# How GPSIMD forms the high float32r part of the streamed expert weights in both feed-forward layers

A Trainium2 kernel in raw Bass, reviewed for correctness before it was run.

## The reference

~~~python
import numpy as np
import jax
import jax.numpy as jnp
def _softmax(x, axis=-1):
    return jax.nn.softmax(x, axis=axis)
def _gelu(x):
    return jax.nn.gelu(x, approximate=True)
def _silu(x):
    return jax.nn.silu(x)
def _sigmoid(x):
    return jax.nn.sigmoid(x)
def _layernorm(x, axis=-1, eps=1e-05):
    m = jnp.mean(x, axis=axis, keepdims=True)
    v = jnp.var(x, axis=axis, keepdims=True)
    return (x - m) / jnp.sqrt(v + eps)
def _scatter_add(tgt, idx, src, axis=0):
    return tgt.at[idx].add(src)
def _segment_sum(src, seg, n):
    return jax.ops.segment_sum(src, seg, n)
kernel_name = 'mk_xattn_ffn_d2_seqx_r8_b34d01'
def setup_inputs(seed: int=0):
    np.random.seed(seed)
    _w = jnp.asarray
    def _rec_inputs():
        import jax
        import jax.numpy as jnp
        _rk = jax.random.key(seed)
        x = -0.0001033 + 0.9999 * jax.random.normal(jax.random.fold_in(_rk, 1), (2, 512, 128), jnp.float32)
        _lenS = 512 - jax.random.randint(jax.random.fold_in(_rk, 7), (2,), 0, max(1, 512 // 4) + 1, jnp.int32)
        _lenS2 = 77 - jax.random.randint(jax.random.fold_in(_rk, 8), (2,), 0, max(1, 77 // 4) + 1, jnp.int32)
        _ctx_1024P = jax.random.normal(jax.random.fold_in(_rk, 11), (2, 16, 128), jnp.float32)
        _ctx_1024c = jax.random.dirichlet(jax.random.fold_in(_rk, 511), 0.3 * jnp.ones((16,), jnp.float32), (2, 77))
        _ctx_1024t = jnp.einsum('bsk,bkd->bsd', _ctx_1024c, _ctx_1024P)
        _ctx_1024t = _ctx_1024t * jax.lax.rsqrt(jnp.mean(jnp.square(_ctx_1024t)) + 1e-12) * 0.953939
        ctx_1024 = -0.000292821 + 1.00034 * (_ctx_1024t + 0.3 * jax.random.normal(jax.random.fold_in(_rk, 611), (2, 77, 128), jnp.float32))
        return (x, ctx_1024)
    x, ctx_1024 = _rec_inputs()
    def _L0_xattn_setup():
        import jax, jax.numpy as jnp
        import numpy as np
        from jax import lax
        B, T, F = (32, 128, 128)
        CONV_UNITS = 256
        SHORT_UNITS = 256
        RATE = 4
        key = jax.random.key(seed)
        k1, k2, k3 = jax.random.split(key, 3)
        inputs = jax.random.normal(k1, (B, T, F), dtype=jnp.float32)
        memory = jax.random.normal(k2, (B, CONV_UNITS + SHORT_UNITS, F), dtype=jnp.float32)
        conv_w = jax.random.normal(k3, (RATE, F, F), dtype=jnp.float32) * 0.02
        conv_b = jnp.zeros((F,), dtype=jnp.float32)
        return {'inputs': inputs, 'memory': memory, 'conv_w': conv_w, 'conv_b': conv_b, 'conv_units': CONV_UNITS, 'short_units': SHORT_UNITS, 'rate': RATE}
    _L0_xattn_all = _L0_xattn_setup()
    _L0_xattn_in = {k: v for k, v in _L0_xattn_all.items() if k in ('conv_w', 'conv_b')}
    del _L0_xattn_all
    def _L0_ffn_setup():
        import jax, jax.numpy as jnp
        import numpy as np
        B, T = (2, 256)
        D_MODEL, D_HIDDEN = (128, 256)
        N_EXPERTS, TOP_K = (8, 2)
        N_TOKENS = B * T
        CAPACITY = 2 * N_TOKENS * TOP_K // N_EXPERTS
        key = jax.random.key(seed)
        k_x, k_rw, k_w, k_v, k_o = jax.random.split(key, 5)
        x = jax.random.normal(k_x, (B, T, D_MODEL), jnp.float32)
        router_w = jax.random.normal(k_rw, (N_EXPERTS, D_MODEL), jnp.float32) * D_MODEL ** (-0.5)
        router_b = jnp.zeros((N_EXPERTS,), jnp.float32)
        W = jax.random.normal(k_w, (N_EXPERTS, D_MODEL, D_HIDDEN), jnp.float32) * D_MODEL ** (-0.5)
        V = jax.random.normal(k_v, (N_EXPERTS, D_MODEL, D_HIDDEN), jnp.float32) * D_MODEL ** (-0.5)
        W_out = jax.random.normal(k_o, (N_EXPERTS, D_HIDDEN, D_MODEL), jnp.float32) * D_HIDDEN ** (-0.5)
        return {'x': x, 'router_w': router_w, 'router_b': router_b, 'W': W, 'V': V, 'W_out': W_out}
    _L0_ffn_all = _L0_ffn_setup()
    _L0_ffn_in = {k: v for k, v in _L0_ffn_all.items() if k in ('router_w', 'router_b', 'W', 'V', 'W_out')}
    del _L0_ffn_all
    def _L1_xattn_setup():
        import jax, jax.numpy as jnp
        import numpy as np
        DIM = 128
        NUM_HEADS = 16
        HEAD_DIM = DIM // NUM_HEADS
        key = jax.random.key(seed)
        ks = jax.random.split(key, 11)
        B, N, C = (2, 256, DIM)
        s = 1.0 / np.sqrt(C)
        inp = {'q': jax.random.normal(ks[0], (B, N, C), jnp.float32), 'k': jax.random.normal(ks[1], (B, N, C), jnp.float32), 'v': jax.random.normal(ks[2], (B, N, C), jnp.float32), 'Wq': jax.random.normal(ks[3], (C, C), jnp.float32) * s, 'bq': jnp.zeros((C,), jnp.float32), 'Wk': jax.random.normal(ks[4], (C, C), jnp.float32) * s, 'bk': jnp.zeros((C,), jnp.float32), 'Wv': jax.random.normal(ks[5], (C, C), jnp.float32) * s, 'bv': jnp.zeros((C,), jnp.float32), 'Wo': jax.random.normal(ks[6], (C, C), jnp.float32) * s, 'bo': jnp.zeros((C,), jnp.float32)}
        return inp
    _L1_xattn_all = _L1_xattn_setup()
    _L1_xattn_in = {k: v for k, v in _L1_xattn_all.items() if k in ('Wq', 'bq', 'Wk', 'bk', 'Wv', 'bv', 'Wo', 'bo')}
    del _L1_xattn_all
    def _L1_ffn_setup():
        import jax, jax.numpy as jnp
        import numpy as np
        NUM_EXPERTS = 160
        TOP_K = 8
        ROUTED_SCALE = 2.5
        HIDDEN = 128
        INTER = 64
        key = jax.random.key(seed)
        ks = jax.random.split(key, 7)
        B, S = (1, 256)
        return {'hidden_states': jax.random.normal(ks[0], (B, S, HIDDEN), dtype=jnp.float32), 'router_w': jax.random.normal(ks[1], (NUM_EXPERTS, HIDDEN), dtype=jnp.float32) * 0.02, 'expert_bias': jnp.zeros((NUM_EXPERTS,), dtype=jnp.float32), 'w_gate': jax.random.normal(ks[2], (NUM_EXPERTS, INTER, HIDDEN), dtype=jnp.float32) * 0.02, 'w_down': jax.random.normal(ks[3], (NUM_EXPERTS, HIDDEN, INTER), dtype=jnp.float32) * 0.02, 'w_gate_shared': jax.random.normal(ks[4], (INTER, HIDDEN), dtype=jnp.float32) * 0.02, 'w_down_shared': jax.random.normal(ks[5], (HIDDEN, INTER), dtype=jnp.float32) * 0.02}
    _L1_ffn_all = _L1_ffn_setup()
    _L1_ffn_in = {k: v for k, v in _L1_ffn_all.items() if k in ('router_w', 'expert_bias', 'w_gate', 'w_down', 'w_gate_shared', 'w_down_shared')}
    del _L1_ffn_all
    return {'x': x, 'ctx_1024': ctx_1024, 'L0_xattn_conv_w': _L0_xattn_in['conv_w'], 'L0_xattn_conv_b': _L0_xattn_in['conv_b'], 'L0_ffn_router_w': _L0_ffn_in['router_w'], 'L0_ffn_router_b': _L0_ffn_in['router_b'], 'L0_ffn_W': _L0_ffn_in['W'], 'L0_ffn_V': _L0_ffn_in['V'], 'L0_ffn_W_out': _L0_ffn_in['W_out'], 'L1_xattn_Wq': _L1_xattn_in['Wq'], 'L1_xattn_bq': _L1_xattn_in['bq'], 'L1_xattn_Wk': _L1_xattn_in['Wk'], 'L1_xattn_bk': _L1_xattn_in['bk'], 'L1_xattn_Wv': _L1_xattn_in['Wv'], 'L1_xattn_bv': _L1_xattn_in['bv'], 'L1_xattn_Wo': _L1_xattn_in['Wo'], 'L1_xattn_bo': _L1_xattn_in['bo'], 'L1_ffn_router_w': _L1_ffn_in['router_w'], 'L1_ffn_expert_bias': _L1_ffn_in['expert_bias'], 'L1_ffn_w_gate': _L1_ffn_in['w_gate'], 'L1_ffn_w_down': _L1_ffn_in['w_down'], 'L1_ffn_w_gate_shared': _L1_ffn_in['w_gate_shared'], 'L1_ffn_w_down_shared': _L1_ffn_in['w_down_shared']}
def reference(x, ctx_1024, L0_xattn_conv_w, L0_xattn_conv_b, L0_ffn_router_w, L0_ffn_router_b, L0_ffn_W, L0_ffn_V, L0_ffn_W_out, L1_xattn_Wq, L1_xattn_bq, L1_xattn_Wk, L1_xattn_bk, L1_xattn_Wv, L1_xattn_bv, L1_xattn_Wo, L1_xattn_bo, L1_ffn_router_w, L1_ffn_expert_bias, L1_ffn_w_gate, L1_ffn_w_down, L1_ffn_w_gate_shared, L1_ffn_w_down_shared):
    import jax
    import jax.numpy as jnp
    def _L0_xattn_ref(inputs, memory, conv_w, conv_b, conv_units, short_units, rate):
        import jax, jax.numpy as jnp
        import numpy as np
        from jax import lax
        B, T, F = (32, 128, 128)
        CONV_UNITS = 256
        SHORT_UNITS = 256
        RATE = 4
        b, t, f = inputs.shape
        conv_mem = memory[:, :conv_units]
        short_mem = memory[:, -short_units:]
        old_memory = short_mem[:, :t]
        compression = lax.conv_general_dilated(old_memory, conv_w, window_strides=(rate,), padding='VALID', dimension_numbers=('NWC', 'WIO', 'NWC')) + conv_b
        tc = compression.shape[1]
        new_short = jnp.concatenate([short_mem[:, t:], inputs], axis=1)
        new_conv = jnp.concatenate([conv_mem[:, tc:], compression], axis=1)
        return jnp.concatenate([new_conv, new_short], axis=1)
    def _L0_ffn_ref(x, router_w, router_b, W, V, W_out):
        import jax, jax.numpy as jnp
        import numpy as np
        B, T = (2, 256)
        D_MODEL, D_HIDDEN = (128, 256)
        N_EXPERTS, TOP_K = (8, 2)
        N_TOKENS = B * T
        CAPACITY = 2 * N_TOKENS * TOP_K // N_EXPERTS
        Bq, Tq, D = x.shape
        N = Bq * Tq
        x_flat = x.reshape(N, D)
        router_logits = x_flat @ router_w.T + router_b
        top_vals, top_ids = jax.lax.top_k(router_logits, TOP_K)
        top_probs = jax.nn.softmax(top_vals, axis=-1)
        x_pad = jnp.concatenate([x_flat, jnp.zeros((1, D), x_flat.dtype)], axis=0)
        probs_pad = jnp.concatenate([top_probs, jnp.zeros((1, TOP_K), top_probs.dtype)], axis=0)
        out = jnp.zeros((N + 1, D), x_flat.dtype)
        for e in range(N_EXPERTS):
            tok, slot = jnp.nonzero(top_ids == e, size=CAPACITY, fill_value=(N, 0))
            w = probs_pad[tok, slot][:, None]
            xin = x_pad[tok]
            a = xin @ W[e]
            b = xin @ V[e]
            y = a * (b * jax.nn.sigmoid(b)) @ W_out[e]
            out = out.at[tok].add(y * w)
        return out[:N].reshape(Bq, Tq, D)
    def _L1_xattn_ref(q, k, v, Wq, bq, Wk, bk, Wv, bv, Wo, bo):
        import jax, jax.numpy as jnp
        import numpy as np
        DIM = 128
        NUM_HEADS = 16
        HEAD_DIM = DIM // NUM_HEADS
        B, Nq, C = q.shape
        Nkv = k.shape[1]
        H, D = (NUM_HEADS, HEAD_DIM)
        qh = (q @ Wq.T + bq).reshape(B, Nq, H, D).transpose(0, 2, 1, 3)
        kh = (k @ Wk.T + bk).reshape(B, Nkv, H, D).transpose(0, 2, 1, 3)
        vh = (v @ Wv.T + bv).reshape(B, Nkv, H, D).transpose(0, 2, 1, 3)
        scale = D ** (-0.5)
        attn = jax.nn.softmax(jnp.einsum('bhqd,bhkd->bhqk', qh, kh) * scale, axis=-1)
        out = jnp.einsum('bhqk,bhkd->bhqd', attn, vh)
        out = out.transpose(0, 2, 1, 3).reshape(B, Nq, C)
        return out @ Wo.T + bo
    def _L1_ffn_ref(hidden_states, router_w, expert_bias, w_gate, w_down, w_gate_shared, w_down_shared):
        import jax, jax.numpy as jnp
        import numpy as np
        NUM_EXPERTS = 160
        TOP_K = 8
        ROUTED_SCALE = 2.5
        HIDDEN = 128
        INTER = 64
        B, S, H = hidden_states.shape
        x = hidden_states.reshape(-1, H)
        T = x.shape[0]
        logits = x @ router_w.T + expert_bias[None, :]
        probs = jax.nn.sigmoid(logits)
        top_w, top_idx = jax.lax.top_k(probs, TOP_K)
        top_w = top_w / (jnp.sum(top_w, axis=-1, keepdims=True) + 1e-09)
        top_w = top_w * ROUTED_SCALE
        combine = jnp.zeros((T, NUM_EXPERTS), dtype=x.dtype)
        combine = combine.at[jnp.arange(T)[:, None], top_idx].set(top_w)
        h1 = jax.nn.silu(jnp.einsum('th,eih->eti', x, w_gate))
        h1w = h1 * combine.T[:, :, None]
        routed = jnp.einsum('eti,ehi->th', h1w, w_down)
        shared = jax.nn.silu(x @ w_gate_shared.T) @ w_down_shared.T
        return (routed + shared).reshape(B, S, H)
    x = x + _L0_xattn_ref(ctx_1024, _layernorm(x, axis=-1), L0_xattn_conv_w, L0_xattn_conv_b, 256, 256, 4)
    x = x + _L0_ffn_ref(_layernorm(x, axis=-1), L0_ffn_router_w, L0_ffn_router_b, L0_ffn_W, L0_ffn_V, L0_ffn_W_out)
    x = x + _L1_xattn_ref(_layernorm(x, axis=-1), ctx_1024, ctx_1024, L1_xattn_Wq, L1_xattn_bq, L1_xattn_Wk, L1_xattn_bk, L1_xattn_Wv, L1_xattn_bv, L1_xattn_Wo, L1_xattn_bo)
    x = x + _L1_ffn_ref(_layernorm(x, axis=-1), L1_ffn_router_w, L1_ffn_expert_bias, L1_ffn_w_gate, L1_ffn_w_down, L1_ffn_w_gate_shared, L1_ffn_w_down_shared)
    return x
_drawn_inputs = setup_inputs
def setup_inputs(seed=0):
    import zlib
    import numpy as np
    out = dict(_drawn_inputs(seed))
    spreads = {'L0_xattn_conv_b': (0.0, 0.423),
     'L0_ffn_router_b': (0.0, 0.1),
     'L1_xattn_bq': (0.0, 0.473),
     'L1_xattn_bk': (0.0, 0.8),
     'L1_xattn_bv': (0.0, 0.1),
     'L1_xattn_bo': (0.0, 0.1),
     'L1_ffn_expert_bias': (0.0, 0.8)}
    factors = {'L1_ffn_router_w': 5.717,
     'L1_ffn_w_gate': 5.446,
     'L1_ffn_w_down': 5.412,
     'L1_ffn_w_gate_shared': 4.811,
     'L1_ffn_w_down_shared': 4.705}
    for name, (base, spread) in spreads.items():
        noise = np.random.default_rng([zlib.crc32(name.encode()), seed]).standard_normal(out[name].shape)
        drawn = base * np.exp(spread * noise) if base else spread * noise
        out[name] = jnp.asarray(drawn.astype(out[name].dtype))
    for name, factor in factors.items():
        out[name] = (out[name] * factor).astype(out[name].dtype)
    return out
~~~

## The kernel before

This version passed the check below.

Parts that the change does not touch are left out, as marked.

~~~python
import concourse.bass as bass
from concourse import mybir
from contextlib import ExitStack
F32 = mybir.dt.float32
F32R = mybir.dt.float32r
BF16 = mybir.dt.bfloat16
ALU = mybir.AluOpType
ACT = mybir.ActivationFunctionType
AX = mybir.AxisListType
P = 128
B, T, C = 2, 512, 77
NT = B * T // P
HALF = 512
EPS = 1e-5
UNITS, RATE = 256, 4
NCONV = (C - RATE) // RATE + 1
CONV_ROWS = NCONV * RATE
E0, HID0, CAPACITY = 8, 256, 256
H, D = 16, 8
GROUPS, HG = 4, 4
STACK = 3 * HG * D
SCALE = D ** -0.5
E1, INTER, TOP, ROUTED_SCALE = 160, 64, 8, 2.5
KT = 4
EK = E1 // KT
ROUNDS1 = EK // 2
SIG_LOW, SIG_HIGH = -88.72, 17.33
SPLIT = {}
# ... lines 29 to 33 left out
NSPLIT = _at
IDENT, ULT, ONES, TRI, HMASK, HSEL = 0, P, 2 * P, 3 * P, 3 * P + 64, 3 * P + 68
NCONST = 3 * P + 84
RB0, BV, BO, EB = 0, E0, E0 + P, E0 + 2 * P
NROWS = E0 + 2 * P + E1
def build_program(nc, x, ctx, conv_w, conv_b, split_in, consts_in, rows_in, bqk_in, w0_in, sel0_in, w1_in, sel1_in, out):
    stack = ExitStack()
    with stack:
        def sb(name, shape, dt=F32):
            return stack.enter_context(nc.sbuf_tensor(name, shape, dt))
        def sem(name):
            return stack.enter_context(nc.semaphore(name))
# ... lines 46 to 59 left out
        par_lo = sb("par_lo", [P, NSPLIT], F32R)
        const = sb("const", [P, NCONST])
        ident_bf = sb("ident_bf", [P, P], BF16)
        rows = sb("rows", [P, NROWS])
# ... lines 64 to 83 left out
        parts1 = sb("parts1", [P, NT, KT, 3, EK], BF16)
        combT1 = sb("combT1", [3 * EK, KT, NT * P], BF16)
        k3 = sb("k3", [STACK, GROUPS, B, C])
        k3_part = sb("k3_part", [STACK, GROUPS, B, C], F32R)
        k_stack = sb("k_stack", [P, B, H, C], F32R)
        v_ones = sb("v_ones", [C, B, H, D + 1])
        q_stack = sb("q_stack", [P, GROUPS, NT * P], F32R)
        nmax = sb("nmax", [P, 2, H])
        nmax_pad = sb("nmax_pad", [P, 2, P])
        NE = 4
        exps = sb("exps", [C, NE, HALF])
        inv = sb("inv", [P, NT, H])
        onat = sb("onat", [P, NT, P])
        oT_hi = sb("oT_hi", [P, NT * P], F32R)
        oT_lo = sb("oT_lo", [P, NT * P], F32R)
        raw = [sb(f"raw{s}", [P, 1024]) for s in range(2)]
        w_hi = [sb(f"w_hi{s}", [P, 1024], F32R) for s in range(2)]
        w_lo = [sb(f"w_lo{s}", [P, 1024], F32R) for s in range(2)]
        sel = [sb(f"sel{s}", [3 * EK, P], BF16) for s in range(2)]
        silu_out = sb("silu_out", [P, 2, HALF])
        gated = sb("gated", [P, 2, HALF])
        hw = sb("hw", [P, 2, HALF])
        NH = 4
        h_hi = [sb(f"h_hi{i}", [P, HALF], F32R) for i in range(NH)]
        h_lo = [sb(f"h_lo{i}", [P, HALF], F32R) for i in range(NH)]
        yT = shifted[:, 0:NT, :].rearrange("p n d -> p (n d)")
        bank = [stack.enter_context(nc.psum_tensor(f"bank{i}", [P, HALF], F32)) for i in range(8)]
        acc = bank[6:8]
        def hi(name, a=0, b=None):
            s, e = SPLIT[name]
            return par_hi[:, s + a:(e if b is None else s + b)]
        def lo(name, a=0, b=None):
            s, e = SPLIT[name]
            return par_lo[:, s + a:(e if b is None else s + b)]
        ident = const[:, IDENT:IDENT + P]
        zeroed = sem("zeroed")
        x_loaded = sem("x_loaded")
        shift_loaded = sem("shift_loaded")
        add_loaded = sem("add_loaded")
        conv_loaded = sem("conv_loaded")
        par_loaded = sem("par_loaded")
        const_loaded = sem("const_loaded")
        rows_loaded = sem("rows_loaded")
        eps_set = sem("eps_set")
        par_split = sem("par_split")
        ident_cast = sem("ident_cast")
        dve_step = sem("dve_step")
        act_step = sem("act_step")
        pool_step = sem("pool_step")
        var_ready = sem("var_ready")
        std_ready = sem("std_ready")
        xn_ready = sem("xn_ready")
        xT_psum = sem("xT_psum")
        xT_hi_ready = sem("xT_hi_ready")
        xT_lo_ready = sem("xT_lo_ready")
        convT_psum = sem("convT_psum")
        conv_x_ready = sem("conv_x_ready")
        conv_done = sem("conv_done")
        logits0 = sem("logits0")
        diff_ready = sem("diff_ready")
        exp_ready = sem("exp_ready")
        chosen_ready = sem("chosen_ready")
        place_ready = sem("place_ready")
        parts0_ready = sem("parts0_ready")
        combT0_psum = sem("combT0_psum")
        combT0_ready = sem("combT0_ready")
        k_psum = sem("k_psum")
        v_psum = sem("v_psum")
        k3_ready = sem("k3_ready")
        k_stack_ready = sem("k_stack_ready")
        v_ready = sem("v_ready")
        q_psum = sem("q_psum")
        q_hi_ready = sem("q_hi_ready")
        q_lo_ready = sem("q_lo_ready")
        scores_ready = sem("scores_ready")
        nmax_ready = sem("nmax_ready")
        nmaxT_psum = sem("nmaxT_psum")
        q_max_ready = [sem(f"q_max_ready{b}") for b in range(B)]
        scoresT_ready = sem("scoresT_ready")
        exp_done = sem("exp_done")
        pv_done = sem("pv_done")
        onat_ready = sem("onat_ready")
        oT_psum = sem("oT_psum")
        oT_hi_ready = sem("oT_hi_ready")
        oT_lo_ready = sem("oT_lo_ready")
        proj_done = sem("proj_done")
        logits1 = sem("logits1")
        lg1_ready = sem("lg1_ready")
        prob_ready = sem("prob_ready")
        parts1_ready = sem("parts1_ready")
        combT1_psum = sem("combT1_psum")
        combT1_ready = sem("combT1_ready")
        shared_gate = sem("shared_gate")
        shared_silu = sem("shared_silu")
        shared_hi = sem("shared_hi")
        shared_lo = sem("shared_lo")
        shared_down = sem("shared_down")
        yT_ready = sem("yT_ready")
        y_psum = sem("y_psum")
        out_ready = sem("out_ready")
        stored = sem("stored")
        class Stream:
            def __init__(self, tag, rounds, per, two_gates, lag):
                self.rounds, self.per, self.two_gates, self.lag = rounds, per, two_gates, lag
                self.units = rounds * per
                self.loaded = [sem(f"{tag}_loaded{s}") for s in range(2)]
                self.split = sem(f"{tag}_split")
                self.b_ready = sem(f"{tag}_b_ready")
                self.a_ready = sem(f"{tag}_a_ready")
                self.c_ready = sem(f"{tag}_c_ready")
                self.silu = sem(f"{tag}_silu")
                self.gated = sem(f"{tag}_gated")
                self.hw = sem(f"{tag}_hw")
                self.hi = sem(f"{tag}_hi")
                self.lo = sem(f"{tag}_lo")
                self.down = sem(f"{tag}_down")
        s0 = Stream("l0", E0, 2 * (HID0 // P), True, 2)
        s1 = Stream("l1", ROUNDS1, 2 * KT, False, 3)
        def operands(s, v, slot):
            part, half = divmod(v, 2)
            cols = slice(half * HALF, (half + 1) * HALF)
            if s is s0:
                lin = slice(part * P, part * P + P)
                gate = slice(HID0 + part * P, HID0 + part * P + P)
                down = slice(2 * HID0 + part * P, 2 * HID0 + part * P + P)
                return gate, lin, down, sel[slot][0:3 * E0, :], combT0[:, cols], half
            gate = slice(part * P, part * P + P)
            down = slice(KT * P + part * P, KT * P + part * P + P)
            return gate, None, down, sel[slot][:, :], combT1[:, part, cols], half
        def wait(eng, s, value):
            if not (isinstance(value, int) and value <= 0):
                eng.wait_ge(s, value)
        def run_pairs(eng, s, body):
            body(0, 0)
            with eng.Fori(1, s.rounds // 2) as j:
                body(j * (2 * s.per), j * 2)
        block = stack.enter_context(nc.Block())
        @block.sync
        def _(sp):
            x_flat = x.rearrange("b t d -> (b t) d")
            sp.wait_ge(zeroed, 1)
            for b in range(B):
                t0 = b * (NT // B)
                last = UNITS - NCONV - P
                first = T - UNITS - C - P
                for dst, src in ((shifted[:, t0, :], x[b, NCONV:NCONV + P, :]),
                                 (shifted[0:last, t0 + 1, :], x[b, NCONV + P:UNITS, :]),
                                 (shifted[:, t0 + 2, :], x[b, UNITS + C:UNITS + C + P, :]),
                                 (shifted[0:first, t0 + 3, :], x[b, UNITS + C + P:T, :]),
                                 (shifted[0:CONV_ROWS, NT + b, :], x[b, UNITS:UNITS + CONV_ROWS, :])):
                    sp.dma_start(dst, src).then_inc(shift_loaded, 16)
            sp.dma_start(resid[:, :, :], x_flat.rearrange("(n p) d -> p n d", p=P)).then_inc(x_loaded, 16)
            def load(s, src, sel_src, cols, n_sel):
                def body(u, r):
                    for i in range(2):
                        if not isinstance(r, int) or r + i >= 2:
                            wait(sp, s.split, (r + i) * 2 - 2)
                            wait(sp, s.c_ready, u + (i - 1) * s.per)
                        elif s is s1:
                            sp.wait_ge(s0.c_ready, s0.units)
                            sp.wait_ge(s0.split, 2 * s0.rounds)
                        sp.dma_start(raw[i][:, 0:cols], src[r + i, :, :]).then_inc(s.loaded[i], 16)
                        sp.dma_start(sel[i][0:n_sel, :], sel_src[r + i, :, :]).then_inc(s.loaded[i], 16)
                run_pairs(sp, s, body)
            load(s0, w0_in, sel0_in.bitcast(BF16), 3 * HID0, 3 * E0)
            load(s1, w1_in, sel1_in.bitcast(BF16), 2 * KT * P, 3 * EK)
            for half in range(2):
                sp.wait_ge(out_ready, half + 1)
                n = NT // 2
                sp.dma_start(out.rearrange("b t d -> (b t) d").rearrange("(n p) d -> p n d", p=P)[:, half * n:half * n + n, :],
                             resid[:, half * n:half * n + n, :]).then_inc(stored, 16)
            sp.wait_ge(stored, 32)
        @block.gpsimd
        def _(pool):
            steps = [0]
            def step(ins):
                steps[0] += 1
                ins.then_inc(pool_step, 1)
                pool.wait_ge(pool_step, steps[0])
            pool.memset(shifted[:, :, :], 0.0).then_inc(zeroed, 1)
            pool.memset(addend[:, :, :], 0.0).then_inc(zeroed, 1)
            pool.memset(eps[:, :], EPS).then_inc(eps_set, 1)
            pool.memset(conv_x[:, :, :, :], 0.0).then_inc(zeroed, 1)
            pool.memset(nmax_pad[:, :, :], 0.0).then_inc(zeroed, 1)
            pool.memset(v_ones[:, :, :, :], 1.0).then_inc(zeroed, 1)
            pool.wait_ge(const_loaded, 16)
            pool.tensor_copy(ident_bf[:, :], ident).then_inc(ident_cast, 1)
            pool.wait_ge(par_loaded, 16)
            pool.tensor_copy(par_hi[:, :], par[:, :]).then_inc(par_split, 1)
            pool.wait_ge(par_split, 1)
            pool.tensor_tensor(par_lo[:, :], par[:, :], par_hi[:, :].bitcast(F32), ALU.subtract).then_inc(par_split, 1)
            def split(s, cols):
                def body(u, r):
                    for i in range(2):
                        pool.wait_ge(s.loaded[i], r * 16 + 32)
                        wait(pool, s.down, u + (i - 1) * s.per)
                        if s is s1 and isinstance(r, int):
                            pool.wait_ge(s0.down, s0.units)
                            pool.wait_ge(s0.split, 2 * s0.rounds)
                        wait(pool, s.split, (r + i) * 2)
                        pool.tensor_copy(w_hi[i][:, 0:cols], raw[i][:, 0:cols]).then_inc(s.split, 1)
                        pool.wait_ge(s.split, (r + i) * 2 + 1)
                        pool.tensor_tensor(w_lo[i][:, 0:cols], raw[i][:, 0:cols], w_hi[i][:, 0:cols].bitcast(F32),
                                           ALU.subtract).then_inc(s.split, 1)
                run_pairs(pool, s, body)
            def k_stack_steps():
                pool.wait_ge(k3_ready, GROUPS)
                step(pool.tensor_copy(k3_part[:, :, :, :], k3[:, :, :, :]))
                low = slice(2 * HG * D, STACK)
                step(pool.tensor_tensor(k3_part[low, :, :, :], k3[low, :, :, :], k3_part[low, :, :, :].bitcast(F32),
                                        ALU.subtract))
                for b in range(B):
                    for g in range(GROUPS):
                        step(pool.tensor_tensor(
                            k_stack[0:STACK, b, g * HG:(g + 1) * HG, :],
                            k3_part[:, g, b, :].bitcast(F32).unsqueeze(1).broadcast_to([STACK, HG, C]),
                            const[0:STACK, HMASK:HMASK + HG].unsqueeze(2).broadcast_to([STACK, HG, C]),
                            ALU.mult))
                    last = pool.tensor_copy(k_stack[STACK:P, b, :, :],
                                            const[STACK:P, HSEL:HSEL + H].unsqueeze(2).broadcast_to([P - STACK, H, C]))
                    last.then_inc(k_stack_ready, 1)
                    pool.wait_ge(k_stack_ready, b + 1)
            k_stack_steps()
            split(s0, 3 * HID0)
            split(s1, 2 * KT * P)
        def split_halves_act(act, n):
            for half in range(2):
                act.wait_ge(xT_psum, 2 * n + half + 1)
                act.activation(xT_hi[:, half * HALF:(half + 1) * HALF], bank[half][:, :], ACT.Copy)\
                    .then_inc(xT_hi_ready, 1)
        @block.scalar
        def _(act):
            act.dma_start(const[:, :], consts_in).then_inc(const_loaded, 16)
            act.dma_start(par[:, :], split_in).then_inc(par_loaded, 16)
            act.dma_start(conv_w_sb[:, :, :], conv_w.rearrange("r f o -> f r o")).then_inc(conv_loaded, 16)
            act.wait_ge(zeroed, 2)
            for b in range(B):
                act.dma_start(addend[UNITS - NCONV - P:P, b * (NT // B) + 1, :],
                              conv_b.unsqueeze(0).broadcast_to([NCONV, P])).then_inc(add_loaded, 16)
                act.dma_start(addend[T - C - 3 * P:P, b * (NT // B) + 3, :], ctx[b, :, :]).then_inc(add_loaded, 16)
            act.dma_start(rows[:, :], rows_in.broadcast_to([P, NROWS])).then_inc(rows_loaded, 16)
            act.dma_start(bqk[:, :], bqk_in).then_inc(rows_loaded, 16)
            def ln_std(n, tiles):
                act.wait_ge(var_ready, n + 1)
                act.activation(std[:, 0:tiles, :], mv[:, 0:tiles, 1:2], ACT.Sqrt, bias=eps[:, :]).then_inc(std_ready, 1)
            act.wait_ge(eps_set, 1)
            ln_std(0, NT + B)
            act.wait_ge(rows_loaded, 32)
            for g in range(GROUPS):
                act.wait_ge(k_psum, g // 2 * 2 + 2)
                act.activation(k3[:, g, :, :], bank[2 + g // 2][0:STACK, (g % 2) * B * C:(g % 2 + 1) * B * C]
                               .rearrange("p (b c) -> p b c", b=B),
                               ACT.Identity, bias=bqk[:, GROUPS + g:GROUPS + g + 1]).then_inc(k3_ready, 1)
            ln_std(1, NT)
            split_halves_act(act, 0)
            act.wait_ge(diff_ready, 1)
            act.activation(top0[:, 3, :], top0[:, 2, :], ACT.Exp).then_inc(exp_ready, 1)
            def stream(s):
                def silu(u, v):
                    wait(act, s.b_ready, u + v + 1)
                    wait(act, s.gated if s.two_gates else s.hw, u + v - 1)
                    src = bank[(2 if s.two_gates else 0) + v % 2]
                    act.activation(silu_out[:, v % 2, :], src[:, :], ACT.Silu).then_inc(s.silu, 1)
                def high(u, v):
                    wait(act, s.hw, u + v + 1)
                    wait(act, s.down, u + v + 1 - NH)
                    act.activation(h_hi[v % NH][:, :], hw[:, v % 2, :], ACT.Copy).then_inc(s.hi, 1)
                def body(u, r):
                    for v in range(2 * s.per):
                        silu(u, v)
                        if not (isinstance(u, int) and v == 0):
                            high(u, v - 1)
                run_pairs(act, s, body)
                high(s.units, -1)
            def out_halves(n):
                act.wait_ge((s0, s1)[n].down, (s0, s1)[n].units)
                act.activation(yT[:, 0:HALF], acc[0][:, :], ACT.Copy).then_inc(yT_ready, 1)
            stream(s0)
            out_halves(0)
            ln_std(2, NT)
            split_halves_act(act, 1)
            for i in range(B * GROUPS):
                g, b = i % GROUPS, i // GROUPS
                act.wait_ge(q_psum, i + 1)
                act.activation(q_stack[0:STACK, g, b * T:(b + 1) * T], bank[2 + i % 2][0:STACK, :], ACT.Identity,
                               bias=bqk[:, g:g + 1]).then_inc(q_hi_ready, 1)
            act.wait_ge(nmaxT_psum, NT // B)
            for g in range(GROUPS):
                act.activation(q_stack[STACK:P, g, 0:T], bank[0][STACK:P, :], ACT.Copy).then_inc(q_max_ready[0], 1)
            for i in range(B * H):
                act.wait_ge(scoresT_ready, i + 1)
                wait(act, pv_done, i + 1 - NE)
                act.activation(exps[:, i % NE, :], bank[i % 4][0:C, :], ACT.Exp, scale=SCALE).then_inc(exp_done, 1)
            for b in range(B):
                act.wait_ge(oT_psum, b + 1)
                act.activation(oT_hi[:, b * T:(b + 1) * T], bank[b][:, :], ACT.Copy).then_inc(oT_hi_ready, 1)
            ln_std(3, NT)
            split_halves_act(act, 2)
            act.wait_ge(lg1_ready, 1)
            act.activation(prob1[:, :, :], lg1[:, :, :], ACT.Sigmoid).then_inc(prob_ready, 1)
            for half in range(2):
                act.wait_ge(shared_gate, half + 1)
                act.activation(hw[:, half, :], bank[4 + half][:, :], ACT.Silu).then_inc(shared_silu, 1)
                act.wait_ge(shared_silu, half + 1)
                act.activation(h_hi[half][:, :], hw[:, half, :], ACT.Copy).then_inc(shared_hi, 1)
            for k in (0, 1):
                act.wait_ge(combT1_psum, k + 1)
                act.activation(combT1[:, k, :], bank[k][:, :].bitcast(BF16)[0:3 * EK, :], ACT.Copy)\
                    .then_inc(combT1_ready, 1)
            stream(s1)
            out_halves(1)
        @block.vector
        def _(dve):
            steps = [0]
            def step(ins):
                steps[0] += 1
                ins.then_inc(dve_step, 1)
                dve.wait_ge(dve_step, steps[0])
            def layer_norm(n, src, tiles):
                last = None
                for t in range(tiles):
                    last = dve.bn_stats(stats[:, t, :], src[:, t, :])
                step(last)
                for t in range(tiles):
                    last = dve.bn_aggr(mv[:, t, :], stats[:, t, :])
                last.then_inc(var_ready, 1)
                dve.wait_ge(std_ready, n + 1)
                step(dve.reciprocal(rstd[:, 0:tiles, :], std[:, 0:tiles, :]))
                order = list(range(NT, tiles)) + list(range(min(tiles, NT)))
                for t in order:
                    dve.tensor_scalar(xn[:, t, :], src[:, t, :], mv[:, t, 0:1], rstd[:, t, :], ALU.subtract, ALU.mult)\
                        .then_inc(xn_ready, 1)
            def split_halves(n):
                for half in range(2):
                    cols = slice(half * HALF, (half + 1) * HALF)
                    dve.wait_ge(xT_hi_ready, 2 * n + half + 1)
                    dve.tensor_tensor(xT_lo[:, cols], bank[half][:, :], xT_hi[:, cols].bitcast(F32), ALU.subtract)\
                        .then_inc(xT_lo_ready, 1)
            dve.wait_ge(shift_loaded, 16 * 5 * B)
            layer_norm(0, shifted, NT + B)
            dve.wait_ge(convT_psum, 1)
            dve.wait_ge(zeroed, 3)
            at = UNITS - NCONV - P
            dve.tensor_copy(conv_x[:, :, :, at:P],
                            bank[0][:, 0:B * P].rearrange("p (b m) -> p b m", b=B)[:, :, 0:CONV_ROWS]
                            .rearrange("p b (j r) -> p b r j", r=RATE)).then_inc(conv_x_ready, 1)
            dve.wait_ge(x_loaded, 16)
            dve.wait_ge(xn_ready, NT + B)
            step(dve.tensor_tensor(resid[:, :, :], resid[:, :, :], xn[:, 0:NT, :], ALU.add))
            dve.wait_ge(add_loaded, 16 * 2 * B)
            odd = resid[:, :, :].rearrange("p (n two) d -> p n two d", two=2)[:, :, 1, :]
            step(dve.tensor_tensor(odd, odd, addend[:, :, :].rearrange("p (n two) d -> p n two d", two=2)[:, :, 1, :],
                                   ALU.add))
            dve.wait_ge(conv_done, 1)
            ones4 = resid[:, :, :].rearrange("p (b n) d -> p b n d", b=B)[:, :, 1, :]
            step(dve.tensor_tensor(ones4, ones4, bank[1][:, 0:B * P].rearrange("p (b d) -> p b d", b=B), ALU.add))
            dve.wait_ge(v_psum, 1)
            dve.wait_ge(zeroed, 5)
            dve.wait_ge(rows_loaded, 32)
            for b in range(B):
                dve.tensor_tensor(v_ones[:, b, :, 0:D],
                                  bank[4][0:C, b * P:(b + 1) * P].rearrange("p (h d) -> p h d", h=H),
                                  rows[0:C, BV:BV + P].rearrange("p (h d) -> p h d", h=H), ALU.add).then_inc(v_ready, 1)
            layer_norm(1, resid, NT)
            split_halves(0)
            dve.wait_ge(logits0, 1)
            step(dve.tensor_tensor(lg0[:, :, :], bank[5][:, 0:NT * E0].rearrange("p (n e) -> p n e", n=NT),
                                   rows[:, RB0:RB0 + E0].unsqueeze(1).broadcast_to([P, NT, E0]), ALU.add))
            other = lg0[:, :, :].unsqueeze(2).broadcast_to([P, NT, E0, E0])
            own = lg0[:, :, :].unsqueeze(3).broadcast_to([P, NT, E0, E0])
            dve.tensor_tensor(pair_gt[:, :, :, :], other, own, ALU.is_gt)
            step(dve.tensor_tensor(pair_eq[:, :, :, :], other, own, ALU.is_equal))
            flat = "p n a b -> p n (a b)"
            dve.wait_ge(const_loaded, 16)
            step(dve.tensor_tensor(pair_eq[:, :, :, :].rearrange(flat), pair_eq[:, :, :, :].rearrange(flat),
                                   const[:, TRI:TRI + E0 * E0].unsqueeze(1).broadcast_to([P, NT, E0 * E0]), ALU.mult))
            step(dve.tensor_tensor(pair_gt[:, :, :, :], pair_gt[:, :, :, :], pair_eq[:, :, :, :], ALU.add))
            step(dve.tensor_reduce(rank0[:, :, :], pair_gt[:, :, :, :], AX.X, ALU.add))
            step(dve.tensor_scalar(chosen0[:, :, :], rank0[:, :, :], 2.0, None, ALU.is_lt))
            dve.tensor_scalar(second0[:, :, :], rank0[:, :, :], 1.0, None, ALU.is_equal).then_inc(chosen_ready, 1)
            dve.tensor_scalar(first0[:, :, :], rank0[:, :, :], 0.0, None, ALU.is_equal)
            step(dve.tensor_reduce(top0[:, 0, :], lg0[:, :, :], AX.X, ALU.max))
            step(dve.tensor_tensor(tmp0[:, :, :], lg0[:, :, :], second0[:, :, :], ALU.mult))
            step(dve.tensor_reduce(top0[:, 1, :], tmp0[:, :, :], AX.X, ALU.add))
            dve.tensor_tensor(top0[:, 2, :], top0[:, 1, :], top0[:, 0, :], ALU.subtract).then_inc(diff_ready, 1)
            dve.wait_ge(exp_ready, 1)
            step(dve.tensor_scalar(top0[:, 4, :], top0[:, 3, :], 1.0, None, ALU.add))
            step(dve.reciprocal(top0[:, 4, :], top0[:, 4, :]))
            step(dve.tensor_tensor(top0[:, 5, :], top0[:, 3, :], top0[:, 4, :], ALU.mult))
            step(dve.tensor_tensor(first0[:, :, :], first0[:, :, :],
                                   top0[:, 4, :].unsqueeze(2).broadcast_to([P, NT, E0]), ALU.mult))
            step(dve.tensor_tensor(second0[:, :, :], second0[:, :, :],
                                   top0[:, 5, :].unsqueeze(2).broadcast_to([P, NT, E0]), ALU.mult))
            step(dve.tensor_tensor(comb0[:, :, :], first0[:, :, :], second0[:, :, :], ALU.add))
            dve.wait_ge(place_ready, 1)
            step(dve.scalar_tensor_tensor(comb0[:, :, :], bank[4][:, 256:256 + NT * E0].rearrange("p (n e) -> p n e", n=NT),
                                          float(CAPACITY), comb0[:, :, :], ALU.is_lt, ALU.mult))
            def three_parts(src, dst, rest):
                step(dve.tensor_copy(dst(0), src))
                step(dve.tensor_tensor(rest, src, dst(0), ALU.subtract))
                step(dve.tensor_copy(dst(1), rest))
# ... lines 485 to 488 left out
            def stream(s):
                def multiply(u, v):
# ... lines 491 to 494 left out
                    if s.two_gates:
                        wait(dve, s.a_ready, u + v + 1)
                        dve.tensor_tensor(gated[:, i, :], src, bank[i][:, :], ALU.mult).then_inc(s.gated, 1)
                        wait(dve, s.gated, u + v + 1)
                        src = gated[:, i, :]
                    wait(dve, s.c_ready, u + v + 1)
                    wait(dve, s.hi, u + v - 1)
                    wait(dve, s.lo, u + v - 1)
                    dve.tensor_tensor(hw[:, i, :], src, c[:, :], ALU.mult).then_inc(s.hw, 1)
                def low(u, v):
                    wait(dve, s.hi, u + v + 1)
# ... lines 506 to 525 left out
            step(dve.tensor_tensor(resid[:, :, :], resid[:, :, :],
                                   rows[:, BO:BO + P].unsqueeze(1).broadcast_to([P, NT, P]), ALU.add))
            mid = slice(HG * D, 2 * HG * D)
            for i in range(B * GROUPS):
# ... lines 530 to 553 left out
            for b in range(B):
                dve.wait_ge(pv_done, (b + 1) * H)
                for k in range(2):
# ... lines 557 to 559 left out
                    for t in range(2):
                        dve.tensor_tensor(onat[:, t0 + t, :].rearrange("p (h d) -> p h d", h=H), pv[:, t, :, 0:D],
                                          inv[:, t0 + t, :].unsqueeze(2).broadcast_to([P, H, D]), ALU.mult)\
                            .then_inc(onat_ready, 1)
            for b in range(B):
                cols = slice(b * T, (b + 1) * T)
                dve.wait_ge(oT_hi_ready, b + 1)
                dve.tensor_tensor(oT_lo[:, cols], bank[b][:, :], oT_hi[:, cols].bitcast(F32), ALU.subtract)\
                    .then_inc(oT_lo_ready, 1)
            for b in range(B):
# ... lines 570 to 574 left out
            for k, (t0, t1) in enumerate(((0, 3), (3, 6), (6, 8))):
                dve.wait_ge(logits1, k + 1)
                last = dve.tensor_tensor(lg1[:, t0:t1, :],
                                         bank[2 + k if k < 2 else 6][:, 0:(t1 - t0) * E1].rearrange("p (n e) -> p n e", e=E1),
                                         rows[:, EB:EB + E1].unsqueeze(1).broadcast_to([P, t1 - t0, E1]), ALU.add)
            last.then_inc(lg1_ready, 1)
            dve.wait_ge(lg1_ready, 1)
# ... lines 582 to 594 left out
            for t in range(NT):
                last = dve.scalar_tensor_tensor(comb1[:, t, :], key1[:, t, :], -1e38, prob1[:, t, :],
                                                ALU.is_lt, ALU.mult, accum_out=sum1[:, t:t + 1])
            step(last)
            step(dve.tensor_scalar(sum1[:, :], sum1[:, :], 1e-9, None, ALU.add))
            step(dve.reciprocal(sum1[:, :], sum1[:, :]))
            for t in range(NT):
                last = dve.tensor_scalar(comb1[:, t, :], comb1[:, t, :], sum1[:, t:t + 1], ROUTED_SCALE,
                                         ALU.mult, ALU.mult)
            step(last)
            by_k = "p n (k e) -> p n k e"
# ... lines 606 to 613 left out
        def _(pe):
            mm = nc.tensor.matmul
            def three(dst, w, rhs, start, stop):
# ... lines 617 to 619 left out
                return mm(dst, wl, rh, start=False, stop=stop)
            def cols(half):
                c = slice(half * HALF, (half + 1) * HALF)
                return xT_hi[:, c], xT_lo[:, c]
# ... lines 624 to 664 left out
            picks = chosen0[:, :, :].rearrange("p n e -> p (n e)")
            mm(place, const[:, ULT:ULT + P], picks, start=True, stop=False)
            for d in range(1, NT):
                last = mm(place[:, d * E0:], const[:, ONES:ONES + P], picks[:, 0:(NT - d) * E0], start=False,
                          stop=d == NT - 1)
            last.then_inc(place_ready, 1)
# ... lines 671 to 676 left out
            def stream(s, opened):
                def up(u, r, v):
                    slot, i = v // s.per, v % 2
                    gate, lin, _, pick, comb, half = operands(s, v % s.per, slot)
                    if v % s.per == 0:
                        pe.wait_ge(s.split, (r + slot) * 2 + 2)
                    wait(pe, s.silu, u + v - 1)
                    three(bank[(2 if s.two_gates else 0) + i][:, :], (w_hi[slot][:, gate], w_lo[slot][:, gate]), cols(half),
                          True, True).then_inc(s.b_ready, 1)
                    if s.two_gates:
                        wait(pe, s.gated, u + v - 1)
                        three(bank[i][:, :], (w_hi[slot][:, lin], w_lo[slot][:, lin]), cols(half), True, True)\
                            .then_inc(s.a_ready, 1)
                    if v % s.per == 0:
# ... lines 691 to 693 left out
                def down(u, v, first=False, last=False):
                    slot = (v // s.per) % 2
                    _, _, cols_down, _, _, half = operands(s, v % s.per, slot)
                    wait(pe, s.lo, u + v + 1)
                    three(acc[half][:, :], (w_hi[slot][:, cols_down], w_lo[slot][:, cols_down]),
                          (h_hi[v % NH][:, :], h_lo[v % NH][:, :]), first, last).then_inc(s.down, 1)
                def body(u, r):
# ... lines 701 to 718 left out
            for i in range(B * GROUPS):
# ... lines 720 to 722 left out
                wait(pe, q_lo_ready, i - 1)
                three(bank[2 + i % 2][0:STACK, :], (hi("wq", *c), lo("wq", *c)), cols(b), True, True).then_inc(q_psum, 1)
            pe.wait_ge(k_stack_ready, B)
            def turn_max(t):
# ... lines 727 to 782 left out
            for half in range(2):
                three(bank[4 + half][:, :], (hi("wgs"), lo("wgs")), cols(half), True, True).then_inc(shared_gate, 1)
            pe.wait_ge(lg1_ready, 1)
            for half in range(2):
# ... lines 787 to 798 left out
def kernel(x, ctx_1024, L0_xattn_conv_w, L0_xattn_conv_b, L0_ffn_router_w, L0_ffn_router_b, L0_ffn_W, L0_ffn_V,
# ... lines 800 to 832 left out
    consts_in[:, ULT:ULT + P] = i[:, None] < i[None, :]
    consts_in[:, ONES:ONES + P] = 1
    e = np.arange(E0)
    consts_in[:, TRI:TRI + E0 * E0] = (e[None, :] < e[:, None]).reshape(1, E0 * E0)
# ... lines 837 to 854 left out
    args = [nc.dram_tensor(n, a.shape, mybir.dt.from_np(a.dtype), kind="ExternalInput").ap() for n, a in arrays.items()]
    out = nc.dram_tensor("out", (B, T, P), F32, kind="ExternalOutput").ap()
# ... lines 857 to 860 left out
~~~

## The change

The split stage turns each float32 weight slab in `raw[i]` into a float32r high part and a float32r remainder, so that three matmuls recover near-float32 products. This version forms the high part with an elementwise multiply by a broadcast column of ones taken from the constants tile, writing to the float32r tile `w_hi[i]`. The remainder is still `raw - w_hi`, and the semaphore protocol around both instructions stays as it was.

~~~diff
--- before.py
+++ after.py
@@ -280,9 +280,11 @@
                         if s is s1 and isinstance(r, int):
                             pool.wait_ge(s0.down, s0.units)
                             pool.wait_ge(s0.split, 2 * s0.rounds)
                         wait(pool, s.split, (r + i) * 2)
-                        pool.tensor_copy(w_hi[i][:, 0:cols], raw[i][:, 0:cols]).then_inc(s.split, 1)
+                        pool.tensor_tensor(w_hi[i][:, 0:cols], raw[i][:, 0:cols],
+                                           const[:, ONES:ONES + 1].broadcast_to([P, cols]), ALU.mult)\
+                            .then_inc(s.split, 1)
                         pool.wait_ge(s.split, (r + i) * 2 + 1)
                         pool.tensor_tensor(w_lo[i][:, 0:cols], raw[i][:, 0:cols], w_hi[i][:, 0:cols].bitcast(F32),
                                            ALU.subtract).then_inc(s.split, 1)
                 run_pairs(pool, s, body)
~~~

## The check

The check is the build for the chip, then a run in the instruction-level simulator with its race detector on. The run must end, and the outputs must be finite and agree with the reference within bounds. The ways it can end:

A. it passes
B. a data race: two accesses to the same memory (SBUF, PSUM or DRAM) that nothing orders, a PSUM bank conflict among them
C. a semaphore race: a wait that different increments can meet, or an increment or clear that is not ordered with a wait and can change what the wait sees
D. deadlock or hang: instructions wait on each other for ever, whether the build finds the cycle, the simulator stops, or the run times out
E. NaN or inf turns up in an output or on the way
F. wrong values: finite, but they differ from the reference by more than the check allows
G. a read of memory that was never written or still holds another tile's data, or an access out of bounds
H. the build refuses the kernel: no space, an operand or instruction that the hardware rules do not allow, or a check of the builder such as low-precision accumulation
I. the chip stops the program with an error

## The review, before the run

The edit swaps one GPSIMD instruction in `split`. The output `w_hi[i][:, 0:cols]`, the input `raw[i][:, 0:cols]` and the `.then_inc(s.split, 1)` are unchanged. The one new access is a read of `const[:, ONES:ONES + 1]`.

**The new operand.** `const` is written by one DMA, `act.dma_start(const[:, :], consts_in).then_inc(const_loaded, 16)`. Pool executes `pool.wait_ge(const_loaded, 16)` before `ident_bf`, long before `split`, so the read is ordered in both streams. No shown line writes `const` again. The other users (PE operands, the DVE `TRI` mask, Pool's `ident_bf` copy, `HMASK` and `HSEL`) only read. Column ONES is 256, and `consts_in[:, ONES:ONES + P] = 1` fills columns 256 to 383 on all rows. ULT ends at 256 and TRI starts at 384, so nothing overlaps. Every partition reads 1.0.

**Shape and build.** `[P, 1]` broadcast to `[P, cols]` has step 0 in the innermost dimension. The k_stack multiply already does this on GPSIMD with `const[...].unsqueeze(2).broadcast_to([STACK, HG, C])`, which also has float32 inputs, `ALU.mult` and a float32r output. `cols` is 768 for s0 and 1024 for s1, and `raw` is 1024 wide. All three operands start at partition 0, are float32 wide and lie in SBUF, so Pool touches no PSUM.

**Semaphore counts.** Round n = r + i waits for split >= 2n, increments to 2n + 1, waits for 2n + 1, then the subtract makes 2n + 2. PE waits `(r + slot) * 2 + 2`, which is both halves. Totals are 16 for s0 (8 rounds) and 40 for s1 (20 rounds), as before. `s.loaded[i]` gains 32 per pair of rounds, and the wait `r * 16 + 32` gives 32, 64, 96 for r = 0, 2, 4.

**Reuse of raw.** SP refills slot i for round n after split >= 2n - 2, which is reached only when the subtract of round n - 2 has finished. That covers the multiply's read as well.

**Reuse of w_hi.** Pool waits `s.down` >= u + (i - 1) * per, meaning every down product of round n - 2 is complete. PE runs in order, so that round's earlier up products are done too. At the start of s1, `s0.down >= s0.units` and `s0.split >= 2 * s0.rounds` guard both slots.

**Read after write inside the split.** The subtract reads `w_hi` only after `pool.wait_ge(s.split, (r + i) * 2 + 1)`, which follows completion of the multiply.

**Uninitialised reads.** The DMA fills `raw[i][:, 0:cols]` with the same width, and `const` is loaded whole.

**Timing.** A two-input Pool instruction costs about 2.6 cycles per element against roughly line rate for one input (the Trainium skill, "GPSIMD Engine Reference"). At 1024 columns that is of the order of one to two microseconds more per round, over 28 rounds. It also contends with VectorE for the shared read interface. Consumers wait on counts rather than time, so this slows the stream without reordering it. No new wait exists that could close a cycle.

**Numerics.** Multiplying by 1.0 is exact in fp32, so the only rounding is the write to float32r, which the copy also performed. This place deserves the least trust: the split needs the write of a `tensor_tensor` result to round as a copy's does. Existing `tensor_tensor` writers of float32r tiles (`w_lo`, `par_lo`, `xT_lo`, `k_stack`) show that the builder accepts it as a producer for the PE. They say less about rounding, because remainders and masked values hardly depend on it. Since the conversion belongs to the output dtype, the same rounding is expected. If the write did not round, `w_hi` would equal `raw` and `w_lo` would be zero, leaving one reduced-precision weight term. Routing uses `par_hi`/`par_lo` and would be untouched, so even then the error would be a small relative one in expert outputs.

Chances: A 94%, B 1%, C 0.5%, D 0.5%, E 0.5%, F 1.5%, G 0.5%, H 1.3%, I 0.2%.

Forecast: A

## The result

The version passed the check.

## An earlier try

An earlier version of this change was refused by the build:

~~~text
AssertionError: tensor_tensor on nc.gpsimd: max with in0 dt.float32, in1 dt.float32 and out dt.float32r has no Pool-engine datapath: with a floating-point out the Pool engine runs only pow, or add, subtract and mult on floating-point inputs (neuron-cc: NCC_IBIR766 "the Pool engine only supports pow/add/subtract/mult for float TensorTensor", or NCC_IXCG966 / NCC_IXCG083 when in0 is a 32- or 64-bit integer); use nc.vector.tensor_tensor
  line 308, in _: split(s0, 3 * HID0)
  line 289, in split: run_pairs(pool, s, body)
  line 217, in run_pairs: body(0, 0)
  line 284, in body: pool.tensor_tensor(w_hi[i][:, 0:cols], raw[i][:, 0:cols], raw[i][:, 0:cols], ALU.max)\
~~~

From that version to this one:

~~~diff
--- before.py
+++ after.py
@@ -275,19 +275,20 @@
             def split(s, cols):
                 def body(u, r):
                     for i in range(2):
                         pool.wait_ge(s.loaded[i], r * 16 + 32)
                         wait(pool, s.down, u + (i - 1) * s.per)
                         if s is s1 and isinstance(r, int):
                             pool.wait_ge(s0.down, s0.units)
                             pool.wait_ge(s0.split, 2 * s0.rounds)
                         wait(pool, s.split, (r + i) * 2)
-                        pool.tensor_tensor(w_hi[i][:, 0:cols], raw[i][:, 0:cols], raw[i][:, 0:cols], ALU.max)\
+                        pool.tensor_tensor(w_hi[i][:, 0:cols], raw[i][:, 0:cols],
+                                           const[:, ONES:ONES + 1].broadcast_to([P, cols]), ALU.mult)\
                             .then_inc(s.split, 1)
                         pool.wait_ge(s.split, (r + i) * 2 + 1)
                         pool.tensor_tensor(w_lo[i][:, 0:cols], raw[i][:, 0:cols], w_hi[i][:, 0:cols].bitcast(F32),
                                            ALU.subtract).then_inc(s.split, 1)
                 run_pairs(pool, s, body)
             def k_stack_steps():
                 pool.wait_ge(k3_ready, GROUPS)
                 step(pool.tensor_copy(k3_part[:, :, :, :], k3[:, :, :, :]))
                 low = slice(2 * HG * D, STACK)
~~~

## Why

The edit replaces one GPSIMD instruction and leaves every semaphore wait and increment as it was. Four places carried the risk.

**The operation on this engine.** The build can refuse the kernel over this. The earlier try wrote the same `w_hi[i][:, 0:cols]` with `pool.tensor_tensor(w_hi[i][:, 0:cols], raw[i][:, 0:cols], raw[i][:, 0:cols], ALU.max)` and was refused. The message says that with a floating-point out "the Pool engine runs only pow, or add, subtract and mult on floating-point inputs".

The operands were float32, float32 and float32r, as they are now. Between the two versions the operation changed from `max` to `mult`, and the second input from `raw` to the column of ones. `mult` is on the list in the message, and the new version builds. The unchanged kernel already ran `mult` on this engine, with float32 inputs and a float32r output, when filling `k_stack`.

**The new operand.** `const[:, ONES:ONES + 1].broadcast_to([P, cols])` has one writer in the lines shown, the ACT-issued DMA that increments `const_loaded`. Pool passes `pool.wait_ge(const_loaded, 16)` before the `ident_bf` copy, so the DMA has landed before either `split` call.

ONES is 256, and `consts_in[:, ONES:ONES + P] = 1` covers columns 256 to 383 on every row. An offset of one block could have hurt silently: column 384 is the first TRI column, whose test is 0 < 0. Then `w_hi` would be all zero, and the whole weight would rest on `w_lo` (not run).

**The handshake around the slot.** For round n = r + i, Pool waits for split 2n, the multiply makes it 2n + 1, and `pool.wait_ge(s.split, (r + i) * 2 + 1)` holds the subtract until then. The subtract makes 2n + 2, which is what PE's `pe.wait_ge(s.split, (r + slot) * 2 + 2)` needs. Totals are 16 over 8 rounds and 40 over 20.

Leaving out the increment on the multiply would stop Pool at its own wait for 2n + 1 in the first round (not run). SP refills `raw` for round n at split 2n - 2, after the last read of round n - 2. Pool rewrites `w_hi` once `s.down` reaches (n - 1) * per, after the PE products of round n - 2.

**The values.** A multiply by 1.0 leaves each float32 unchanged, so the output write is the only place where the high part can change, as it was with the copy. The remainder is computed from the stored high part, through `w_hi[i][:, 0:cols].bitcast(F32)`. Whatever high part is stored, the remainder is therefore taken against that stored value.

**What the evidence does not settle.** The pass shows agreement within the bounds. It does not show that `w_hi` holds the same bits as after the copy, nor that the write rounds to float32r as the copy's did. No timings are given, so whether the two-input form costs time is not shown.

## On a chip

Nothing shown settles whether a GPSIMD multiply rounds its float32r output on the chip as the simulator does, so the accuracy of the split there is not shown. The SBUF page of the Trainium skill says a VectorE instruction with two SBUF inputs and a GPSIMD instruction that reads SBUF contend for a shared port, where the later one waits for the earlier; by the code's count-based waits that can cost time, not order.

## The review in hindsight

The forecast was right. The deciding step was to look for a precedent: "The k_stack multiply already does this on GPSIMD", with the same operation, the same kind of broadcast, float32 inputs and a float32r output. The refusal of `max` confirms that the operation on this engine was a question the build would ask. The counts for `s.split`, `s.down` and `s.loaded[i]` also agree with the code.

One flaw lies in the numerics fallback. The review says "Routing uses `par_hi`/`par_lo` and would be untouched". That covers only the router weights, whose use is in lines left out.

The router's input is another matter. In the reference the layer-0 feed-forward output is added to `x`, which passes through the layer-1 attention and layer norm into the layer-1 router. An error in the streamed layer-0 expert weights could therefore move a layer-1 top-8 choice. "A small relative one" was not established for that case. The point did not affect the forecast.

## What to carry to other kernels

When an elementwise instruction on GPSIMD changes its operation, check the operation against what that engine runs for those dtypes. Here `max` with a float32r output was refused at build, and `mult` with the same dtypes passed. An instruction already in the kernel with the same engine, operation and dtypes is good evidence. When the edit adds a constant operand, check its column range, its writer and a wait on the reading engine; then check that the replacement still makes the increment its successors count on.
